# A change to a kernel

A Trainium2 kernel in raw Bass. Each change is traced through the code before it is run; then its result is given, and at the end why.

## The inputs

The reference program's inputs, by name, type and shape:

~~~text
L0_attn_x: float32 [4, 512, 128]
L0_attn_norm_w: float32 [128]
L0_attn_norm_b: float32 [128]
L0_attn_in_proj_w: float32 [772, 128]
L0_attn_conv_w: float32 [512, 4]
L0_attn_conv_b: float32 [512]
L0_attn_dt_bias: float32 [4]
L0_attn_A_log: float32 [4]
L0_attn_D: float32 [4]
L0_attn_rms_w: float32 [256]
L0_attn_out_proj_w: float32 [128, 256]
L0_ffn_gate_w: float32 [8, 128]
L0_ffn_w1: float32 [8, 128, 128]
L0_ffn_b1: float32 [8, 128]
L0_ffn_w2: float32 [8, 128, 128]
L0_ffn_b2: float32 [8, 128]
L0_ffn_w3: float32 [8, 128, 128]
L0_ffn_b3: float32 [8, 128]
L0_ffn_sw1: float32 [256, 128]
L0_ffn_sw2: float32 [256, 128]
L0_ffn_sw3: float32 [128, 256]
L0_c: float32 [4, 128]
L0_wmod: float32 [128, 768]
L1_attn_W_q: float32 [128, 128]
L1_attn_W_k: float32 [128, 128]
L1_attn_W_v: float32 [128, 128]
L1_attn_W_o: float32 [128, 128]
L1_ffn_Wr: float32 [128, 8]
L1_ffn_W1: float32 [8, 128, 512]
L1_ffn_W2: float32 [8, 512, 128]
L1_c: float32 [4, 128]
L1_wmod: float32 [128, 768]
~~~

## The kernel

This version passes the check below. Parts that the changes do not touch are left out, as marked.

~~~python
from contextlib import ExitStack
import concourse.bass as bass
from concourse import mybir
F32 = mybir.dt.float32
BF16 = mybir.dt.bfloat16
ALU = mybir.AluOpType
ACT = mybir.ActivationFunctionType
AX_X = mybir.AxisListType.X
P = 128
B, S, D = 4, 512, 128
TPB = S // P
NT = B * TPB
NTOK = B * S
EPS = 1e-5
DI, HEADS, HP = 256, 4, 64
# ... lines 16 to 18 left out
NH, DK = 16, 8
QG = NH // 4
PIECES = 6
# ... lines 22 to 36 left out
PACKS = {
# ... lines 38 to 55 left out
def adaln_kernel(nc, x_in, mod_in, mixw_in, moe0_in, attn_in, moe1_in, const_in, bconst_in, kones_in, out):
    with ExitStack() as ctx:
# ... lines 58 to 60 left out
        def sem(name):
            if name not in sems:
                sems[name] = ctx.enter_context(nc.semaphore(name))
            return sems[name]
        ps = ctx.enter_context(nc.psum_tensor("ps", [P, 8, 512], F32))
# ... lines 66 to 81 left out
        xn = rows[:, :, 0:D]
# ... lines 83 to 85 left out
        mod0 = sb("mod0", [P, B, 3 * D])
        mod1 = sb("mod1", [P, B, 4 * D])
# ... lines 88 to 90 left out
        ones = sb("ones", [P, P])
# ... lines 92 to 97 left out
        KAUG = ARENA - NH // 2 * S
        VA = KAUG - 2 * TPB * NH * 32
# ... lines 100 to 103 left out
            def take(self, n, dt=F32):
                words = n if dt == F32 else n // 2
                v = self.room[:, self.at:self.at + words]
                self.at += words
                assert self.at <= self.size, self.at
                return v if dt == F32 else v.bitcast(dt)
# ... lines 110 to 142 left out
        for name, (lo, hi) in off.items():
# ... lines 144 to 157 left out
        kaug = arena[:, KAUG:ARENA].bitcast(BF16).rearrange("p (k a t) -> p k a t", k=2, a=NH // 2)
        va = arena[:, VA:KAUG].rearrange("p (k t h d) -> p k t h d", k=2, t=TPB, h=NH)
        used = Area(packed["moe0"], offsets(PACKS["moe0"])[1])
        ropet = used.take(4 * S).rearrange("p (k t) -> p k t", k=4)
        qk = used.take(2 * S).rearrange("p (k t) -> p k t", k=2)
        junk = used.take(2 * S, BF16).rearrange("p (k t) -> p k t", k=2)
        pc = ar.take(6 * S, BF16).rearrange("p (a i t) -> p a i t", a=2, i=3)
        pt = ar.take(4 * 2 * S).rearrange("p (k a t) -> p k a t", k=4, a=2)
        mx = ar.take(2 * 16).rearrange("p (k q j) -> p k q j", k=2, q=4)
        mres = ar.take(16).rearrange("p (q j) -> p q j", q=4)
        mpc = ar.take(2 * 48, BF16).rearrange("p (k q j i) -> p k q j i", k=2, q=4, j=4)
        mT = ar.take(2 * S, BF16).rearrange("p (k t) -> p k t", k=2)
        used = Area(packed["mod"], offsets(PACKS["mod"])[1])
        ot = used.take(S)
# ... lines 172 to 178 stand in the diff
        xb = ar.take(NBLK * ROW).rearrange("p (j d) -> p j d", d=ROW)
        xT = ar.take(2 * P).rearrange("p (k s) -> p k s", k=2)
        gs = ar.take(2 * HID).rearrange("p (k h) -> p k h", k=2)
        w1 = ar.take(2 * HID).rearrange("p (k h) -> p k h", k=2)
        ys = ar.take(NBLK * D).rearrange("p (j d) -> p j d", d=D)
# ... lines 184 to 196 left out
        qkd = nc.dram_tensor("qk_parts", (B, 2, NH // 2, 2, PIECES, DK, S), BF16, kind="Internal").ap()
        block = ctx.enter_context(nc.Block())
        BLOCK_GROUPS = [slice(j, min(j + 6, NBLK)) for j in range(0, NBLK, 6)]
# ... lines 200 to 209 left out
        ]
        ring = []
        units, at_slot, maxima_done = [], [], [0]
        for slot in FIRST_PASS:
            at_slot.append(range(len(units), len(units) + len(slot)))
# ... lines 215 to 220 stand in the diff
            for j in range(5):
                ring_projection(b, j)
        for it in range(-2, 17):
            for i in range(8):
                if it + 2 < 16:
                    for n in at_slot[i]:
                        ring.append((("mx", it + 2, n), ("mx", 16 * (it + 2) + maxima_done[n + 1])))
                if i == 2 and 0 <= it + 1 < 16:
                    ring.append((("mT", it + 1), ("mT", it + 2)))
                if i == 3 and 0 <= it - 1:
                    ring.append((("oT", it - 1), ("at", it)))
# ... lines 232 to 253 stand in the diff
                    queue.wait_ge(sem(f"parts_out{a}"), 16 * PIECES * (b + 1))
                elif r.start == 0:
                    queue.wait_ge(sem("parts_late"), 2 * 16 * PIECES * (b - 1))
                aug = (qaug, kaug)[a]
                for hh in range(2):
                    queue.dma_start(aug[HALF * hh:HALF * hh + KR, b % 2, r, :],
                                    qkd[b, a, r, hh].rearrange("r c d t -> (c d) r t")).then_inc(sem(name), 16)
        @block.sync
        def _(sp):
            sp.dma_start(x[:, :, :], x_in).then_inc(sem("ld_x"), 16)
            sp.dma_start(packed["mod"][:, :], mod_in).then_inc(sem("ld_mod"), 16)
            sp.dma_start(packed["const"][:, :], const_in).then_inc(sem("ld_const"), 16)
            sp.dma_start(packed["mixw"][:, :], mixw_in).then_inc(sem("ld_mixw"), 16)
            sp.dma_start(bconst[:, :], bconst_in).then_inc(sem("ld_bconst"), 16)
            sp.dma_start(packed["moe0"][:, :], moe0_in).then_inc(sem("ld_moe0"), 16)
            sp.dma_start(packed["attn"][:, :], attn_in).then_inc(sem("ld_attn"), 16)
            sp.wait_ge(sem("pool_const"), 3)
            sp.dma_start(slots_x.rearrange("(j p) d -> p j d", p=P), zeros[:, :].unsqueeze(1)
                         .to_broadcast([P, NBLK, ROW])).then_inc(sem("slots_clear"), 16)
            sp.wait_ge(sem("x1"), NT)
            sp.dma_start(packed["moe1"][:, :], moe1_in).then_inc(sem("ld_moe1"), 16)
            for k in range(2):
                for hh in range(2):
                    sp.dma_start(kaug[HALF * hh + KR:HALF * hh + KM, k, :, :], kones_in)\
# ... lines 278 to 284 stand in the diff
                sp.wait_ge(sem("mT"), s + 1)
                b, g = divmod(s, QG)
                if g == 0 and b >= 2:
                    sp.wait_ge(sem("pv"), 4 * QG * (b - 1))
                for j in range(4):
                    lo = HALF * (j % 2) + KR
                    sp.dma_start(qaug[lo:lo + 3, b % 2, 2 * g + j // 2, :], mT[3 * j:3 * j + 3, s % 2, :])\
                        .then_inc(sem(f"m_rows{s % 2}"), 16)
            sp.wait_ge(sem("scattered"), 16 * NT)
            slots = slots_x.rearrange("(j p) d -> p j d", p=P)
            for c, js in enumerate(BLOCK_GROUPS):
                sp.dma_start(xb[:, js, :], slots[:, js, :]).then_inc(sem(f"ld_moe1_{c}"), 16)
            sp.wait_ge(sem("returned"), 16 * NBLK)
            for b in range(B):
                sp.dma_start(yt[:, TPB * b:TPB * (b + 1), :], tokens_y[1 + b * S:1 + (b + 1) * S, :]
                             .rearrange("(t p) d -> p t d", p=P)).then_inc(sem(f"ld_moe1_{b}"), 16)
            for b in (1, 0, 2, 3):
                if b == 0:
                    sp.wait_ge(sem("x4_0"), 1)
                else:
                    sp.wait_ge(sem("x4"), b)
                ts = slice(TPB * b, TPB * (b + 1))
                sp.dma_start(out[:, ts, :], x[:, ts, :]).then_inc(sem("stored"), 16)
            sp.wait_ge(sem("stored"), 16 * B)
# ... lines 309 to 315 left out
        def ln_rstd(pool, k, b):
            ts = slice(TPB * b, TPB * (b + 1))
            pool.wait_ge(sem("ln_moments"), NT * k + TPB * (b + 1))
            if k == 0:
                pool.tensor_scalar(nmean[:, ts], mv[:, k, ts, 0], -1.0, None, ALU.mult)
            pool.tensor_scalar(rs[:, k, ts], mv[:, k, ts, 1], EPS, None, ALU.add).then_inc(sem("ln_var"), 1)
            pool.wait_ge(sem("ln_var"), B * k + b + 1)
            pool.tensor_tensor(rs[:, k, ts], rs[:, k, ts], neghalf[:, ts], ALU.pow).then_inc(sem("ln_rstd"), 1)
        def ln_apply(v, k, src, dst, b):
            v.wait_ge(sem("ln_rstd"), B * k + b + 1)
            for t in range(TPB * b, TPB * (b + 1)):
                v.tensor_scalar(dst[:, t, :], src[:, t, :], mv[:, k, t, 0:1], rs[:, k, t:t + 1],
                                ALU.subtract, ALU.mult).then_inc(sem("ln_out"), 1)
        def combine(engine, b, weighted, done, n):
            ts = slice(TPB * b, TPB * (b + 1))
            engine.wait_ge(sem(f"ld_moe1_{b}"), 32)
            engine.tensor_tensor(yt[:, ts, :], yt[:, ts, :], gw[:, ts, :], ALU.mult).then_inc(sem(weighted), 1)
            engine.wait_ge(sem(weighted), n)
            engine.tensor_tensor(x[:, ts, :], x[:, ts, :], yt[:, ts, :], ALU.add).then_inc(sem(done), 1)
        @block.gpsimd
        def _(pool):
            pool.memset(neghalf[:, :], -0.5).then_inc(sem("pool_const"), 1)
            pool.memset(ones[:, :], 1.0).then_inc(sem("pool_const"), 1)
# ... lines 339 to 347 left out
            for i in range(NT + 3):
                if i < NT:
# ... lines 350 to 353 left out
                    x3 = xs[:, t, :].rearrange("p (h e) -> p h e", h=HEADS)
# ... lines 355 to 357 left out
                    pool.tensor_tensor(Dx[:, k], x3, w["D"].unsqueeze(2).to_broadcast([P, HEADS, HP]),
                                       ALU.mult).then_inc(sem("Dx"), 1)
# ... lines 360 to 363 left out
                    pool.tensor_tensor(Xd[:, k], X[:, k], L[:, k, :, P - 1:P].to_broadcast([P, HEADS, HP]),
                                       ALU.mult).then_inc(sem("Xd"), 1)
                if 0 <= i - 2 < NT:
                    t = i - 2
                    pool.wait_ge(sem("ssq"), t + 1)
                    pool.tensor_scalar(rr[:, t:t + 1], ssq[:, t:t + 1], 1.0 / DI, EPS, ALU.mult,
                                       ALU.add).then_inc(sem("msq"), 1)
# ... lines 371 to 373 left out
                if 0 <= i - 3:
                    t = i - 3
                    pool.wait_ge(sem("o_gated"), t + 1)
                    pool.tensor_tensor(x[:, t, :], x[:, t, :], o[:, t % 2, :], ALU.add).then_inc(sem("x1"), 1)
                if i >= 9 and i % TPB == 1:
                    ln_rstd(pool, 2, i // TPB - 2)
            ln_rstd(pool, 2, B - 1)
            pool.wait_ge(sem("ln_out"), 2 * NT + TPB * 2)
            pool.memset(wp[:, :, :].rearrange("p t r -> p (t r)").bitcast(F32), 0.0).then_inc(sem("wp_clear"), 1)
            for i in range(32):
                n, e = divmod(i, E0)
                ts = slice(n * S, (n + 1) * S)
# ... lines 386 to 388 left out
                elif e > 0:
                    pool.wait_ge(sem("yacc"), i)
                if e == 0 and n >= 2:
                    pool.tensor_copy(yacc[:, ts], pr[:, i % 2, :]).then_inc(sem("yacc"), 1)
                else:
                    pool.tensor_tensor(yacc[:, ts], yacc[:, ts], pr[:, i % 2, :], ALU.add).then_inc(sem("yacc"), 1)
                if 2 <= i < 10:
                    k, t = divmod(i - 2, TPB)
                    pool.memset(va[:, k, t, :, :], 0.0).then_inc(sem("va_clear"), 1)
# ... lines 398 to 403 stand in the diff
                if i >= 2:
                    pool.wait_ge(sem("parts"), i - 1)
                pool.tensor_tensor(qk[:, a, :], ropet[:, 2 * a, :], ropet[:, 2 * a + 1, :], ALU.add)\
                    .then_inc(sem("qk"), 1)
            def rest(i):
                a = i % 2
                pool.wait_ge(sem("part_hi"), i + 1)
                pool.tensor_tensor(qk[:, a, :], qk[:, a, :], pc[:, a, 0, :], ALU.subtract).then_inc(sem("res"), 1)
            def last_part(i):
                a = i % 2
                pool.wait_ge(sem("part_mid"), i + 1)
                pool.tensor_tensor(pc[:, a, 2, :], qk[:, a, :], pc[:, a, 1, :], ALU.subtract).then_inc(sem("parts"), 1)
            ln_rstd(pool, 3, 0)
            ln_rstd(pool, 3, 1)
            rotate(0)
            rotate(1)
            rest(0)
            rest(1)
            last_part(0)
# ... lines 423 to 447 stand in the diff
            pool.wait_ge(sem("h4"), B)
            pool.wait_ge(sem("slots_clear"), 16)
            for t in range(NT):
                pool.indirect_dma_start(out=slots_x[:, :], out_offset=bass.IndirectOffsetOnAxis(
                    ap=posu[:, t:t + 1], axis=0), in_=rows[:, t, :], in_offset=None).then_inc(sem("scattered"), 16)
# ... lines 453 to 461 left out
        def _(act):
            act.wait_ge(sem("ld_mod"), 16)
            act.activation(siluc[:, :], w["cT"], ACT.Silu).then_inc(sem("siluc"), 1)
            for b in range(2, B):
                act.wait_ge(sem("ln_rstd"), b + 1)
                for t in range(TPB * b, TPB * (b + 1)):
                    act.activation(h[:, t, :], x[:, t, :], ACT.Identity, bias=nmean[:, t:t + 1])\
                        .then_inc(sem("h_centered"), 1)
                for t in range(TPB * b, TPB * (b + 1)):
                    act.wait_ge(sem("h_centered"), t - 2 * TPB + 1)
                    act.activation(h[:, t, :], h[:, t, :], ACT.Identity, scale=rs[:, 0, t:t + 1])\
                        .then_inc(sem("h_normed"), 1)
            for b in range(B):
                act.wait_ge(sem("mod0_ps"), b + 1)
                act.activation(mod0[:, b, :], ps[:, 1 + b, 0:384], ACT.Identity).then_inc(sem("mod0"), 1)
            for b in range(B):
                act.wait_ge(sem("mod1_ps"), b + 1)
                act.activation(mod1[:, b, :], ps[:, MOD1_BANK[b], :], ACT.Identity).then_inc(sem("mod0"), 1)
# ... lines 480 to 486 left out
            def to_tokens(b):
                for c in range(3):
# ... lines 489 to 491 left out
                    ts = slice(TPB * b, TPB * (b + 1))
                    dst = xs[:, ts, c * P:(c + 1) * P] if c < 2 else Bt[:, ts, :]
                    act.activation(dst, src, ACT.Identity).then_inc(sem("xs_tok"), 1)
# ... lines 495 to 540 left out
            for i in range(NT + 2):
# ... lines 542 to 552 left out
                if 0 <= i - 2:
# ... lines 554 to 557 left out
                    act.activation(yT[:, k].rearrange("p a s -> p (a s)"), ps[:, 6, k * 256:(k + 1) * 256],
                                   ACT.Identity).then_inc(sem("yT"), 1)
# ... lines 560 to 581 left out
            for n in range(2):
                act.wait_ge(sem("z_acc"), 2 * (n + 1))
                act.activation(yacc[:, n * S:(n + 1) * S], ps[:, Z_BANK[n], :], ACT.Identity).then_inc(sem("z_sb"), 1)
            for i in range(32):
# ... lines 586 to 589 left out
                elif i == 0:
# ... lines 591 to 596 left out
                act.activation(s3[:, i % 2, :], ps[:, 4 + i % 2, :], ACT.Identity, bias=w["b3"][:, e:e + 1])\
# ... lines 598 to 600 left out
            def part_hi(b, a):
                act.wait_ge(sem("qk"), 2 * b + a + 1)
                if b == 3:
                    act.wait_ge(sem("parts_late"), 2 * 16 * PIECES)
                elif b >= 1:
                    act.wait_ge(sem(f"parts_out{a}"), 16 * PIECES * b)
                act.activation(pc[:, a, 0, :], qk[:, a, :], ACT.Identity).then_inc(sem("part_hi"), 1)
            def part_mid(b, a):
                act.wait_ge(sem("res"), 2 * b + a + 1)
                act.activation(pc[:, a, 1, :], qk[:, a, :], ACT.Identity).then_inc(sem("part_mid"), 1)
            def probs(u):
                kt = 3 - (u % 8) // 2
                n = S - kt * P
                k = u % 2
                act.wait_ge(sem("st_ps"), u + 1)
                if u >= 4:
# ... lines 617 to 622 stand in the diff
            part_mid(0, 0)
            part_mid(0, 1)
# ... lines 625 to 632 stand in the diff
                    if 0 <= it < 16:
                        probs(8 * it + i)
                    if i == 1 and it >= 1:
                        s = it - 1
                        act.wait_ge(sem("pv"), 4 * (s + 1))
                        if s >= 1:
                            act.wait_ge(sem("at"), s)
                        act.activation(ot[:, :], ps[:, 3, :], ACT.Identity).then_inc(sem("ot"), 1)
                    if i == 2 and 0 <= it + 1 < 16:
                        s = it + 1
                        k = ring_read(act, "mT", s)
                        if s >= 2:
                            act.wait_ge(sem(f"m_rows{s % 2}"), 64 * (s // 2))
                        act.activation(mT[0:12, s % 2, :], ps[0:12, k, 0:256].bitcast(BF16), ACT.Identity)\
                            .then_inc(sem("mT"), 1)
# ... lines 648 to 657 stand in the diff
            act.wait_ge(sem("top_diff"), 1)
            act.activation(rt[:, 10, :, 0], rt[:, 9, :, 0], ACT.Exp).then_inc(sem("top_exp"), 1)
            for j in range(NBLK):
                act.wait_ge(sem("p1_ps"), DENSE + j + 1)
                if j >= 2:
# ... lines 663 to 665 left out
        def _(v):
# ... lines 667 to 672 left out
            ln_apply(v, 0, x, h, 0)
            ln_apply(v, 0, x, h, 1)
            v.wait_ge(sem("modT_ps"), 1)
            n = [0]
            def step(ins):
                n[0] += 1
                ins.then_inc(sem("mod_step"), 1)
                v.wait_ge(sem("mod_step"), n[0])
            step(v.tensor_copy(modT[:, :, :, :].rearrange("p c l b -> p (c l b)"), ps[:, 0, 0:48]))
            g = modT[:, 2:6:3].rearrange("p i l b -> p i (l b)")
            step(v.tensor_scalar(guard_tmp[:, 0], g, 0.0, -0.5, ALU.is_ge, ALU.add))
            step(v.scalar_tensor_tensor(out=guard_tmp[:, 1], in0=g, scalar=-1.0, in1=g, op0=ALU.mult, op1=ALU.max))
            step(v.scalar_tensor_tensor(out=g, in0=guard_tmp[:, 1], scalar=0.25, in1=guard_tmp[:, 0], op0=ALU.max,
                                        op1=ALU.mult))
            v.tensor_scalar(g, g, 2.0, None, ALU.mult).then_inc(sem("modT"), 1)
            v.tensor_scalar(modT[:, 1:5:3], modT[:, 1:5:3], 1.0, None, ALU.add).then_inc(sem("modT"), 1)
            for i in range(B + 4):
                if i < B:
                    b, ts = i, slice(TPB * i, TPB * (i + 1))
                    if b < 2:
                        v.wait_ge(sem("ln_out"), TPB * (b + 1))
                    else:
                        v.wait_ge(sem("h_normed"), TPB * (b - 1))
                    v.wait_ge(sem("mod0"), b + 1)
                    v.tensor_tensor(h[:, ts, :], h[:, ts, :], mod0[:, b, D:2 * D].unsqueeze(1)
                                    .to_broadcast([P, TPB, D]), ALU.mult).then_inc(sem("h_scaled"), 1)
                if 0 <= i - 1 < B:
                    b, ts = i - 1, slice(TPB * (i - 1), TPB * i)
                    v.wait_ge(sem("h_scaled"), b + 1)
                    v.tensor_tensor(h[:, ts, :], h[:, ts, :], mod0[:, b, 0:D].unsqueeze(1)
                                    .to_broadcast([P, TPB, D]), ALU.add).then_inc(sem("h"), 1)
# ... lines 704 to 715 left out
            def softplus():
# ... lines 717 to 742 left out
                for m, ins in enumerate(chain):
                    v.wait_ge(sem("dt_step"), m + 1)
                    ins().then_inc(sem("dt_step"), 1)
# ... lines 746 to 776 left out
            for i in range(NT + 3):
# ... lines 778 to 802 left out
                if 0 <= i - 1 < NT and 0 < (i - 1) % TPB < TPB - 1:
# ... lines 804 to 808 left out
                    v.tensor_tensor(prev[:, k], prev[:, k], stp, ALU.add).then_inc(sem("prev"), 1)
# ... lines 810 to 813 left out
                if 0 <= t < NT:
# ... lines 815 to 821 left out
                    v.tensor_tensor(y3, yd, Dx[:, k], ALU.add).then_inc(sem("y_a"), 1)
                    if c > 0:
                        v.tensor_tensor(Yo[:, :, :], yo, bc(eact[:, 0, t, :]), ALU.mult).then_inc(sem("y_b"), 1)
                if u >= 0:
# ... lines 826 to 829 left out
                    v.scalar_tensor_tensor(out=o[:, l, :], in0=ps[:, 7, P * (1 + l):P * (2 + l)],
                                           scalar=rr[:, u:u + 1], in1=h[:, u, :], op0=ALU.mult,
                                           op1=ALU.add).then_inc(sem("o_sum"), 1)
                if 0 <= t < NT:
                    v.wait_ge(sem("y_a"), t + 1)
                    if c > 0:
                        v.wait_ge(sem("y_b"), 2 * (3 * b + c - 1) + 1)
                        v.tensor_tensor(y3, y3, Yo[:, :, :], ALU.add).then_inc(sem("y_b"), 1)
# ... lines 838 to 870 left out
            def rstep(ins):
                nr[0] += 1
                ins.then_inc(sem("route"), 1)
# ... lines 874 to 888 left out
            v.tensor_tensor(q[0], logits, bc8(one[2]), ALU.subtract).then_inc(sem("gate_shifted"), 1)
# ... lines 890 to 922 left out
            def product(i):
# ... lines 924 to 928 left out
                v.scalar_tensor_tensor(out=pr[:, i % 2, :], in0=ps[:, 6 + i % 2, :], scalar=w["b2"][:, e:e + 1],
                                       in1=s3[:, i % 2, :], op0=ALU.add, op1=ALU.mult).then_inc(sem("pr"), 1)
# ... lines 931 to 939 left out
            def rope(b, j):
                k = ring_read(v, "rope", b, j)
                if b >= 1:
                    v.wait_ge(sem("qk"), 2 * (b - 1) + j // 2 + 1)
                v.tensor_tensor(ropet[:, j, :], ps[:, k, :], w[("cos", "sin")[j % 2]], ALU.mult)\
                    .then_inc(sem("rope"), 1)
            def gated(n):
                ts = slice(n * S, (n + 1) * S)
                v.wait_ge(sem("yacc"), 8 * (n + 1))
                if n >= 2:
                    v.wait_ge(sem("z_acc"), 2 * (n + 1))
                    v.tensor_tensor(yacc[:, ts], yacc[:, ts], ps[:, Z_BANK[n], :], ALU.add).then_inc(sem("y0_sum"), 1)
# ... lines 952 to 954 left out
            def residual(n):
                tt = slice(TPB * n, TPB * (n + 1))
                v.wait_ge(sem("y0T_ps"), n + 1)
                v.tensor_tensor(x[:, tt, :], x[:, tt, :], ps[:, Y0T_BANK[n], :].rearrange("p (t d) -> p t d", t=TPB),
                                ALU.add).then_inc(sem("x2"), 1)
# ... lines 960 to 970 left out
            ln_apply(v, 3, x, xn, 0)
            for i in range(4):
                rope(0, i)
# ... lines 974 to 977 left out
            ln_apply(v, 3, x, xn, 1)
            def router_input(b, step):
                ts = slice(TPB * b, TPB * (b + 1))
                if step == 0:
                    v.wait_ge(sem("x3"), b + 1)
                    ln_stats(v, 4, x, b)
                elif step == 1:
                    ln_moments(v, 4, b)
                elif step == 2:
                    ln_apply(v, 4, x, xn, b)
                elif step == 3:
                    v.wait_ge(sem("ln_out"), NT * 3 + TPB * (b + 3))
                    v.tensor_tensor(xn[:, ts, :], xn[:, ts, :],
                                    mod1[:, b, 2 * D:3 * D].unsqueeze(1).to_broadcast([P, TPB, D]), ALU.mult)\
                        .then_inc(sem("h4_scaled"), 1)
                else:
                    v.wait_ge(sem("h4_scaled"), b + 1)
# ... lines 995 to 1007 stand in the diff
                    v.wait_ge(sem("m_parts"), 4 * (s - 1))
                col = 0
                for c, (qt, j) in enumerate(units[u]):
                    n = P * (qt + 1)
                    done = 16 * s + maxima_done[u] + c
                    if done >= 2:
                        v.wait_ge(sem("mx"), done - 1)
                    v.tensor_tensor_reduce(out=junk[:, done % 2, 0:n], in0=ps[:, k, col:col + n],
                                           in1=w["mask"][:, (3 - qt) * P:4 * P], scale=1.0, scalar=3 * NEG,
# ... lines 1017 to 1038 stand in the diff
                o4 = ps[:, k, :].rearrange("p (q j d) -> p q j d", q=4, j=4)
                if s >= 1:
                    v.wait_ge(sem("at"), s)
                v.reciprocal(rden[:, :, :], o4[:, :, :, DK]).then_inc(sem("rden"), 1)
                v.wait_ge(sem("rden"), s + 1)
                if g == 0 and b >= 1:
                    v.wait_ge(sem("aT"), b)
                v.tensor_tensor(at[:, :, 4 * g:4 * g + 4, :], o4[:, :, :, 0:DK],
                                rden[:, :, :].unsqueeze(3).to_broadcast([P, 4, 4, DK]), ALU.mult).then_inc(sem("at"), 1)
# ... lines 1048 to 1085 stand in the diff
            q[4] = logits
            first_of_largest(q[4], one[2], q[5], q[7], one[3])
            v.wait_ge(sem("rank_ps"), 1)
            d = [dp[:, i] for i in range(6)]
            flat = [dp[:, i].rearrange("p e t -> p (e t)") for i in range(6)]
            rank = ps[:, 7, 0:NT * E1].rearrange("p (e t) -> p e t", e=E1)
            rstep(v.tensor_copy(flat[0], ps[:, 7, NT * E1:2 * NT * E1]))
            rstep(v.tensor_tensor_scan(flat[1], w["segment"], flat[0], 0.0, ALU.mult, ALU.add))
            rstep(v.tensor_tensor(d[2], d[1][:, :, NT - 1:NT].to_broadcast([P, E1, NT]),
                                  w["full"].unsqueeze(1).to_broadcast([P, E1, NT]), ALU.is_gt))
            rstep(v.tensor_reduce(nblk[:, 0, :].unsqueeze(2), d[2], AX_X, ALU.add))
            rstep(v.tensor_tensor_scan(nblk[:, 1, :], ones[:, 0:E1], nblk[:, 0, :], 0.0, ALU.mult, ALU.add))
            rstep(v.tensor_tensor(nblk[:, 2, :], nblk[:, 1, :], nblk[:, 0, :], ALU.subtract))
            rstep(v.tensor_tensor(d[3], d[1], d[0], ALU.subtract))
            rstep(v.scalar_tensor_tensor(out=d[4], in0=nblk[:, 2, :].unsqueeze(2).to_broadcast([P, E1, NT]),
                                         scalar=float(P), in1=d[3], op0=ALU.mult, op1=ALU.add))
            rstep(v.tensor_tensor(d[4], d[4], rank, ALU.add))
            rstep(v.tensor_tensor(d[5], d[4], q[5].rearrange("p t e -> p e t"), ALU.mult))
            rstep(v.tensor_reduce(pos, d[5].rearrange("p e t -> p t e"), AX_X, ALU.add))
            v.tensor_scalar(posu[:, :], pos[:, :, 0], -1.0, None, ALU.add).then_inc(sem("posu"), 1)
            rstep(v.tensor_tensor(blk[:, :, :], nblk[:, 1, :].unsqueeze(1).to_broadcast([P, NBLK, E1]),
                                  w["block"].unsqueeze(2).to_broadcast([P, NBLK, E1]), ALU.is_le))
            rstep(v.tensor_reduce(blk1, blk[:, :, :], AX_X, ALU.add))
            v.tensor_scalar(expert_at[:, :], blk1[:, :, 0], float(E1 - 1), float(HID), ALU.min, ALU.mult)\
                .then_inc(sem("expert_at"), 1)
            rstep(v.scalar_tensor_tensor(out=q[6], in0=q[5], scalar=NEG, in1=q[4], op0=ALU.mult, op1=ALU.add))
            rstep(v.tensor_reduce(one[8], q[6], AX_X, ALU.max))
            v.tensor_tensor(rt[:, 9, :, 0], rt[:, 8, :, 0], rt[:, 2, :, 0], ALU.subtract).then_inc(sem("top_diff"), 1)
            v.wait_ge(sem("top_exp"), 1)
            rstep(v.tensor_scalar(rt[:, 11, :, 0], rt[:, 10, :, 0], 1.0, None, ALU.add))
# ... lines 1116 to 1146 left out
        def _(pe):
# ... lines 1148 to 1161 left out
            for b in range(B):
                if b == 3:
                    pe.wait_ge(sem("mod0"), 1)
# ... lines 1165 to 1168 left out
            def transposes(k, b, bank=6):
                pe.wait_ge(sem("ln_out"), NT * (k - 1) + TPB * (b + 3))
# ... lines 1171 to 1175 left out
            pe.wait_ge(sem("mod0"), 2 * B)
# ... lines 1177 to 1228 left out
            pe.matmul(ps[:, 3, 64:128], ones[:, :], a2, start=True, stop=True).then_inc(sem("acum_ps"), 1)
# ... lines 1230 to 1293 left out
            def router(k, weights, name):
                for b in range(B + 1):
                    if b < B:
                        if k == 4:
                            pe.wait_ge(sem("h4"), b + 1)
# ... lines 1299 to 1305 left out
            def shared_in(j, bank):
                n, i = divmod(j, 2)
                ts = slice(n * S, (n + 1) * S)
# ... lines 1309 to 1392 left out
            def project(b, j):
                k = ring_bank("rope", b, j)
                pe.wait_ge(sem("hT"), 2 * B + b + 1)
                pe.matmul(ps[:, k, :], w[("wq", "wqs", "wk", "wks")[j]], hT[:, b * S:(b + 1) * S], start=True,
                          stop=True).then_inc(sem("ring_ps"), 1)
# ... lines 1398 to 1414 left out
            pe.wait_ge(sem("ld_attn"), 16)
# ... lines 1416 to 1427 left out
            def scores(s, i):
                b, g = divmod(s, QG)
                if b >= 2 and i == 0:
                    pe.wait_ge(sem("aug_group"), 64 * (QG * (b - 2) + g + 1))
# ... lines 1432 to 1445 left out
            def maxima_T(s):
                pe.wait_ge(sem("m_parts"), 4 * (s + 1))
# ... lines 1448 to 1473 left out
            def weighted_values(m):
                s, i = divmod(m, 4)
                b, kt = s // QG, 3 - i
# ... lines 1477 to 1480 left out
                pe.wait_ge(sem("va"), b + 1)
                for j in range(4):
                    mm = pe.matmul(ps[32 * j:32 * j + 32, 3, kt * P:S], va[:, b % 2, kt, 4 * (s % QG) + j, :],
                                   pt[:, (2 * m + j // 2) % 4, j % 2, 0:n], start=(kt == 3), stop=True,
                                   skip_group_check=True)
                mm.then_inc(sem("pv"), 1)
            def o_T(s):
                pe.wait_ge(sem("ot"), s + 1)
                k = ring_bank("oT", s)
                for qt in range(4):
                    mm = pe.transpose(ps[:, k, qt * P:(qt + 1) * P], ot[:, qt * P:(qt + 1) * P], ident)
                mm.then_inc(sem("ring_ps"), 1)
            def a_T(b):
                pe.wait_ge(sem("at"), 4 * (b + 1))
                k = ring_bank("aT", b)
                for qt in range(4):
                    mm = pe.transpose(ps[:, k, qt * P:(qt + 1) * P], at[:, qt].rearrange("p h d -> p (h d)"), ident)
# ... lines 1498 to 1506 stand in the diff
                for j in range(4):
                    if b > 0:
                        project(b, j)
                project_values(b)
            for it in range(-2, 17):
# ... lines 1512 to 1514 left out
                for i in range(8):
# ... lines 1516 to 1522 left out
                    if i == 2 and 0 <= it + 1 < 16:
                        maxima_T(it + 1)
                    if i == 3 and 0 <= it - 1:
                        o_T(it - 1)
                    if i == 5 and it >= 4 and it % 4 == 0:
# ... lines 1528 to 1535 stand in the diff
            pe.wait_ge(sem("ld_moe1"), 16)
            router(4, w["wr"], "gate1_ps")
            pe.wait_ge(sem("route"), ROUTE1)
            hot = rt[:, 5].rearrange("p t e -> p e t")
            pe.matmul(ps[:, 7, 0:NT * E1], w["tri"], hot, start=True, stop=True)
            pe.matmul(ps[:, 7, NT * E1:2 * NT * E1], ones[:, :], hot, start=True, stop=True).then_inc(sem("rank_ps"), 1)
# ... lines 1542 to 1574 left out
def shape_constants():
    import numpy as np
    k = np.arange(P)
    pos = np.arange(S, dtype=np.float32)
    inv = np.float32(10000.0) ** (-np.arange(0, DK, 2, dtype=np.float32) / np.float32(DK))
    ang = (pos[:, None] * inv[None, :]).astype(np.float32)
    d = np.arange(P) % DK
    cos = np.cos(ang)[:, d // 2].T
    sin = np.sin(ang)[:, d // 2].T * np.where(d % 2 == 0, -1.0, 1.0)[:, None]
    mask = np.zeros((P, 4 * P), np.float32)
    mask[:, 3 * P:4 * P] = np.where(k[None, :] > k[:, None], NEG, 0.0)
    const = {
        "ident": np.eye(P), "tri": k[:, None] <= k[None, :], "after": k[:, None] > k[None, :],
        "cos": cos, "sin": sin, "iota": np.broadcast_to(8.0 - np.arange(8), (P, 8)), "mask": mask,
        "segment": np.broadcast_to(np.arange(NT * E1) % NT > 0, (P, NT * E1)),
        "full": np.broadcast_to(P * np.arange(NT), (P, NT)),
        "block": np.broadcast_to(np.arange(NBLK), (P, NBLK)),
        "number": 1 + k[:, None] + P * np.arange(NT)[None, :],
        "spare": 1 + NTOK + k[:, None] + P * np.arange(NBLK)[None, :],
    }
    sel0 = np.zeros((P, 8, P))
# ... lines 1596 to 1598 left out
    bconst = {
        "identb": np.eye(P),
        "causal": np.concatenate([np.where(k[None, :] > k[:, None] % HALF + HALF * qh, NEG, 0.0) for qh in range(2)],
                                 axis=1),
        "half": k[:, None] % HALF == np.arange(HALF)[None, :],
        "sel0": sel0.reshape(P, -1),
# ... lines 1605 to 1611 stand in the diff
    a = {k: np.asarray(v) for k, v in i.items()}
    def rows(v):
        return np.broadcast_to(v, (P, v.shape[-1]))
    def cols(v):
        return v.reshape(-1, P).T
    def experts(wt):
        return wt.transpose(2, 0, 1).reshape(P, -1)
    fields = {
        "cT": np.concatenate([a["L0_c"].T, a["L1_c"].T], axis=1),
# ... lines 1621 to 1637 left out
    swap = np.arange(P) ^ 1
# ... lines 1639 to 1662 left out
~~~

## The check

Each version is built for the chip and then run in the instruction-level simulator with its race detector on. The run must end, and the outputs must be finite and agree with the reference within bounds. A version can fail by a data race, a semaphore race, a deadlock, NaN or inf, wrong values, a read of memory that it has not written, or a refusal by the build. The simulator fills memory that was never written with NaN and refuses most reads of bytes that still belong to an earlier tile.

## Change 1, to the kernel above

~~~diff
--- before.py
+++ after.py
@@ -172,7 +172,7 @@
         rden = ar.take(16).rearrange("p (q j) -> p q j", q=4)
         at = ar.take(TPB * D).rearrange("p (q h d) -> p q h d", q=TPB, h=NH)
         aT = used.take(S)
-        ao = used.take(S)
+        wog = used.take(B * D).rearrange("p (b d) -> p b d", b=B)
         assert ar.at <= VA
         ar.at = later
         ar.take(12 * NT * 8)
@@ -215,6 +215,11 @@
             for parts in slot:
                 units.append(parts)
                 maxima_done.append(maxima_done[-1] + len(parts))
+        ROPE_AT = {(2, 0): 0, (2, 1): 1, (2, 2): 2, (2, 3): 2, (3, 0): 4, (3, 1): 5, (3, 2): 6, (3, 3): 6}
+        def ropes_at(it, i):
+            return [bj for bj, at_it in ROPE_AT.items() if at_it == it and i == (1 if bj[1] == 2 else 5)]
+        def parts_at(it):
+            return {3: (2, 0), 4: (2, 1), 7: (3, 0), 8: (3, 1)}.get(it + 1)
         def ring_projection(b, j):
             ring.append(((("rope", b, j), ("rope", 4 * b + j + 1)) if j < 4 else (("va", b), ("va", b + 1))))
         for b in (0, 1):
@@ -232,22 +237,21 @@
                 if i == 5 and it >= 4 and it % 4 == 0:
                     ring.append((("aT", it // 4 - 1), ("aT", it // 4)))
                 if i == 7 and it >= 4 and it % 4 == 0:
-                    ring.append((("ao", it // 4 - 1), ("ao", it // 4)))
-                if it in (2, 6) and i % 2 == 0:
-                    ring_projection((it + 6) // 4, i // 2)
+                    ring.append((("ao", it // 4 - 1), ("x3", it // 4)))
+                for b, j in ropes_at(it, i):
+                    ring_projection(b, j)
                 if it in (4, 8) and i == 6:
                     ring_projection((it + 4) // 4, 4)
         ring_at = {item: n for n, (item, _) in enumerate(ring)}
         def ring_read(engine, *item):
             engine.wait_ge(sem("ring_ps"), ring_at[item] + 1)
             return ring_at[item] % RING
-        def parts_out(queue, b, i):
-            for a in range(2):
-                queue.wait_ge(sem(("part_hi", "part_mid", "parts")[i]), 2 * b + a + 1)
-                for c in range(PIECES):
-                    if ((0, 0, 0, 1, 1, 2), (0, 1, 2, 0, 1, 0))[a][c] == i:
-                        queue.dma_start(qkd[b, a, :, :, c].rearrange("r h d t -> (r h) d t"), pc[:, a, i, :])\
-                            .then_inc(sem(f"parts_out{a}" if b < 2 else "parts_late"), 16)
+        def parts_out(queue, b, a, i):
+            queue.wait_ge(sem(("part_hi", "part_mid", "parts")[i]), 2 * b + a + 1)
+            for c in range(PIECES):
+                if ((0, 0, 0, 1, 1, 2), (0, 1, 2, 0, 1, 0))[a][c] == i:
+                    queue.dma_start(qkd[b, a, :, :, c].rearrange("r h d t -> (r h) d t"), pc[:, a, i, :])\
+                        .then_inc(sem(f"parts_out{a}" if b < 2 else "parts_late"), 16)
         def relayout(queue, name, b, r):
             for a in range(2):
                 if r.start == 0 and b < 2:
@@ -278,7 +282,8 @@
                         .then_inc(sem("aug_first0"), 16)
             for b in range(2):
                 for i in range(3):
-                    parts_out(sp, b, i)
+                    parts_out(sp, b, 0, i)
+                    parts_out(sp, b, 1, i)
                 relayout(sp, f"aug_first{b}", b, slice(0, 2))
                 relayout(sp, ("aug0", "aug_first1")[b], b, slice(2, 8))
             for s in range(NT):
@@ -398,6 +403,11 @@
                 elif i == 10:
                     pool.wait_ge(sem("va_clear"), 2 * TPB)
                     pool.memset(va[:, :, :, :, DK:DK + 1], 1.0).then_inc(sem("va_clear"), 1)
+                elif i == 11:
+                    pool.wait_ge(sem("ld_attn"), 16)
+                    pool.wait_ge(sem("mod0"), 2 * B)
+                    pool.tensor_tensor(wog[:, :, :], mod1[:, :, 0:D], w["wo"].unsqueeze(1).to_broadcast([P, B, D]),
+                                       ALU.mult).then_inc(sem("wog"), 1)
             def rotate(i):
                 a = i % 2
                 pool.wait_ge(sem("rope"), 2 * (i + 1))
@@ -423,25 +433,58 @@
             last_part(1)
             ln_rstd(pool, 3, 2)
             ln_rstd(pool, 3, 3)
-            for b in range(1, B):
-                rotate(2 * b)
-                rotate(2 * b + 1)
-                rest(2 * b)
-                rest(2 * b + 1)
-                if b >= 2:
-                    parts_out(pool, b, 0)
-                last_part(2 * b)
-                last_part(2 * b + 1)
-                if b >= 2:
-                    parts_out(pool, b, 1)
-                    parts_out(pool, b, 2)
-                    for g in range(QG):
-                        pool.wait_ge(sem("pv"), 4 * (QG * (b - 2) + g + 1))
-                        if b > 2 or g > 0:
-                            pool.wait_ge(sem("aug_group"), 64 * (QG * (b - 2) + g))
-                        relayout(pool, "aug_group", b, slice(2 * g, 2 * g + 2))
-                    ln_rstd(pool, 4, b - 2)
-            ln_rstd(pool, 4, B - 2)
+            def max_parts(s):
+                k = s % 2
+                pool.wait_ge(sem("mx"), 16 * (s + 1))
+                pool.tensor_copy(mpc[:, k, :, :, 0], mx[:, k]).then_inc(sem("m_parts"), 1)
+                pool.wait_ge(sem("m_parts"), 4 * s + 1)
+                pool.tensor_tensor(mres[:, :, :], mx[:, k], mpc[:, k, :, :, 0], ALU.subtract).then_inc(sem("m_parts"), 1)
+                pool.wait_ge(sem("m_parts"), 4 * s + 2)
+                pool.tensor_copy(mpc[:, k, :, :, 1], mres[:, :, :]).then_inc(sem("m_parts"), 1)
+                pool.wait_ge(sem("m_parts"), 4 * s + 3)
+                pool.tensor_tensor(mpc[:, k, :, :, 2], mres[:, :, :], mpc[:, k, :, :, 1], ALU.subtract)\
+                    .then_inc(sem("m_parts"), 1)
+            def router_input(b, step):
+                ts = slice(TPB * b, TPB * (b + 1))
+                if step == 0:
+                    ln_rstd(pool, 4, b)
+                    ln_apply(pool, 4, x, xn, b)
+                elif step == 1:
+                    pool.wait_ge(sem("ln_out"), NT * 3 + TPB * (b + 3))
+                    pool.tensor_tensor(xn[:, ts, :], xn[:, ts, :],
+                                       mod1[:, b, 2 * D:3 * D].unsqueeze(1).to_broadcast([P, TPB, D]), ALU.mult)\
+                        .then_inc(sem("h4_scaled"), 1)
+                else:
+                    pool.wait_ge(sem("h4_scaled"), b + 1)
+                    pool.tensor_tensor(xn[:, ts, :], xn[:, ts, :],
+                                       mod1[:, b, D:2 * D].unsqueeze(1).to_broadcast([P, TPB, D]), ALU.add)\
+                        .then_inc(sem("h4"), 1)
+            def late_relayout(b, g):
+                pool.wait_ge(sem("pv"), 4 * (QG * (b - 2) + g + 1))
+                if b > 2 or g > 0:
+                    pool.wait_ge(sem("aug_group"), 64 * (QG * (b - 2) + g))
+                relayout(pool, "aug_group", b, slice(2 * g, 2 * g + 2))
+            for stage in (rotate, rest, last_part):
+                stage(2)
+                stage(3)
+            for it in range(-1, 15):
+                max_parts(it + 1)
+                if it in (4, 5, 8, 9):
+                    late_relayout(2 if it < 8 else 3, 2 * (it % 4))
+                if parts_at(it):
+                    b, a = parts_at(it)
+                    rest(2 * b + a)
+                    parts_out(pool, b, a, 0)
+                    last_part(2 * b + a)
+                    parts_out(pool, b, a, 1)
+                    parts_out(pool, b, a, 2)
+                if it in (1, 2, 5, 6):
+                    rotate(2 * ((it + 7) // 4) + (it + 1) % 2)
+                if it in (4, 5, 8, 9):
+                    late_relayout(2 if it < 8 else 3, 2 * (it % 4) + 1)
+                if it in (6, 10, 14):
+                    for step in range(3):
+                        router_input(it // 4 - 1, step)
             ln_rstd(pool, 4, B - 1)
             pool.wait_ge(sem("posu"), 1)
             pool.wait_ge(sem("numbers"), 2)
@@ -617,6 +660,13 @@
                     act.wait_ge(sem("pv"), (u - 4) // 2 + 1)
                 act.activation(pt[:, u % 4, :, 0:n], ps[:, 4 + 2 * k:6 + 2 * k, 0:n], ACT.Exp,
                                scale=ATT_SCALE).then_inc(sem("probs"), 1)
+            def values(b):
+                k = ring_read(act, "va", b)
+                act.wait_ge(sem("va_clear"), 2 * TPB + 1)
+                if b >= 2:
+                    act.wait_ge(sem("pv"), 4 * QG * (b - 1))
+                act.activation(va[:, b % 2, :, :, 0:DK], ps[:, k, :].rearrange("p (t h d) -> p t h d", t=TPB, h=NH),
+                               ACT.Identity).then_inc(sem("va"), 1)
             hT_evac(3, 1, 1, 0, bank=4, sequences=range(0, 1))
             part_hi(0, 0)
             part_hi(0, 1)
@@ -625,8 +675,10 @@
             hT_evac(3, 1, 1, 0, bank=4, sequences=range(1, 2))
             for a in range(2):
                 part_hi(1, a)
+            values(0)
             for a in range(2):
                 part_mid(1, a)
+            values(1)
             hT_evac(3, 1, 1, 0, bank=4, sequences=range(2, B))
             for it in range(-2, 17):
                 for i in range(8):
@@ -648,10 +700,12 @@
                     if i == 5 and it >= 4 and it % 4 == 0:
                         k = ring_read(act, "aT", it // 4 - 1)
                         act.activation(aT[:, :], ps[:, k, :], ACT.Identity).then_inc(sem("aT"), 1)
-                    if it in (3, 7) and i in (1, 2):
-                        part_hi((it + 5) // 4, i - 1)
-                    if it in (3, 7) and i in (4, 5):
-                        part_mid((it + 5) // 4, i - 4)
+                    if parts_at(it) and i == 3:
+                        part_hi(*parts_at(it))
+                    if parts_at(it) and i == 5:
+                        part_mid(*parts_at(it))
+                    if it in (4, 8) and i == 6:
+                        values((it + 4) // 4)
             for b in range(B):
                 act.wait_ge(sem("xnT_ps"), B * 3 + b + 1)
                 act.activation(hT[:, b * S:(b + 1) * S], ps[:, 6 + b % 2, :], ACT.Identity).then_inc(sem("hT"), 1)
@@ -995,13 +1049,6 @@
                     v.tensor_tensor(xn[:, ts, :], xn[:, ts, :],
                                     mod1[:, b, D:2 * D].unsqueeze(1).to_broadcast([P, TPB, D]), ALU.add)\
                         .then_inc(sem("h4"), 1)
-            def values(b):
-                k = ring_read(v, "va", b)
-                v.wait_ge(sem("va_clear"), 2 * TPB + 1)
-                if b >= 2:
-                    v.wait_ge(sem("pv"), 4 * QG * (b - 1))
-                v.tensor_copy(va[:, b % 2, :, :, 0:DK], ps[:, k, :].rearrange("p (t h d) -> p t h d", t=TPB, h=NH))\
-                    .then_inc(sem("va"), 1)
             def maximum(s, u):
                 k = ring_read(v, "mx", s, u)
                 if u == 0 and s >= 2:
@@ -1017,22 +1064,6 @@
                                            op0=ALU.add, op1=ALU.max, accum_out=mx[:, s % 2, qt, j:j + 1])\
                         .then_inc(sem("mx"), 1)
                     col += n
-            def max_parts(s, step):
-                k = s % 2
-                if step == 0:
-                    v.wait_ge(sem("mx"), 16 * (s + 1))
-                else:
-                    v.wait_ge(sem("m_parts"), 4 * s + step)
-                if step == 0:
-                    ins = v.tensor_scalar(mpc[:, k, :, :, 0], mx[:, k], -1.0, None, ALU.mult)
-                elif step == 1:
-                    ins = v.scalar_tensor_tensor(out=mres[:, :, :], in0=mx[:, k], scalar=-1.0, in1=mpc[:, k, :, :, 0],
-                                                 op0=ALU.mult, op1=ALU.subtract)
-                elif step == 2:
-                    ins = v.tensor_copy(mpc[:, k, :, :, 1], mres[:, :, :])
-                else:
-                    ins = v.tensor_tensor(mpc[:, k, :, :, 2], mres[:, :, :], mpc[:, k, :, :, 1], ALU.subtract)
-                ins.then_inc(sem("m_parts"), 1)
             def o_norm(s):
                 b, g = divmod(s, QG)
                 k = ring_read(v, "oT", s)
@@ -1048,38 +1079,25 @@
             def attn_out(b):
                 k = ring_read(v, "ao", b)
                 tt = slice(TPB * b, TPB * (b + 1))
-                v.tensor_tensor(ao[:, :].rearrange("p (t d) -> p t d", t=TPB),
-                                ps[:, k, :].rearrange("p (t d) -> p t d", t=TPB),
-                                mod1[:, b, 0:D].unsqueeze(1).to_broadcast([P, TPB, D]), ALU.mult).then_inc(sem("ao"), 1)
-                v.wait_ge(sem("ao"), b + 1)
-                v.tensor_tensor(x[:, tt, :], x[:, tt, :], ao[:, :].rearrange("p (t d) -> p t d", t=TPB), ALU.add)\
+                v.tensor_tensor(x[:, tt, :], x[:, tt, :], ps[:, k, :].rearrange("p (t d) -> p t d", t=TPB), ALU.add)\
                     .then_inc(sem("x3"), 1)
-            for b in range(2):
-                for j in range(4):
-                    if b > 0:
-                        rope(b, j)
-                values(b)
+            for j in range(4):
+                rope(1, j)
             ln_apply(v, 3, x, xn, 2)
             ln_apply(v, 3, x, xn, 3)
             for it in range(-2, 17):
                 for i in range(8):
-                    if i < 2 and 0 <= it + 1 < 16:
-                        max_parts(it + 1, 2 * i)
                     if it + 2 < 16:
                         for u in at_slot[i]:
                             maximum(it + 2, u)
-                    if i < 2 and 0 <= it + 1 < 16:
-                        max_parts(it + 1, 2 * i + 1)
                     if i == 3 and 0 <= it - 1:
                         o_norm(it - 1)
                     if i == 7 and it >= 4 and it % 4 == 0:
                         attn_out(it // 4 - 1)
-                    if it in (2, 6) and i % 2 == 0:
-                        rope((it + 6) // 4, i // 2)
-                    if it in (4, 8) and i == 6:
-                        values((it + 4) // 4)
-                    if it >= 5 and it % 4 == 1 and 2 <= i < 7:
-                        router_input(it // 4 - 1, i - 2)
+                    for b, j in ropes_at(it, i):
+                        rope(b, j)
+                    if it >= 5 and it % 4 == 1 and i in (2, 4) and it < 17:
+                        router_input(it // 4 - 1, i // 2 - 1)
             for step in range(5):
                 router_input(B - 1, step)
             v.wait_ge(sem("gate1_ps"), 1)
@@ -1498,9 +1516,10 @@
                 mm.then_inc(sem("ring_ps"), 1)
             def attn_out(b):
                 pe.wait_ge(sem("aT"), b + 1)
+                pe.wait_ge(sem("wog"), 1)
                 k = ring_bank("ao", b)
                 for qt in range(4):
-                    mm = pe.matmul(ps[:, k, qt * P:(qt + 1) * P], aT[:, qt * P:(qt + 1) * P], w["wo"], start=True,
+                    mm = pe.matmul(ps[:, k, qt * P:(qt + 1) * P], aT[:, qt * P:(qt + 1) * P], wog[:, b, :], start=True,
                                    stop=True)
                 mm.then_inc(sem("ring_ps"), 1)
             for b in range(2):
@@ -1528,8 +1547,8 @@
                         a_T(it // 4 - 1)
                     if i == 7 and it >= 4 and it % 4 == 0:
                         attn_out(it // 4 - 1)
-                    if it in (2, 6) and i % 2 == 0:
-                        project((it + 6) // 4, i // 2)
+                    for b, j in ropes_at(it, i):
+                        project(b, j)
                     if it in (4, 8) and i == 6:
                         project_values((it + 4) // 4)
             pe.wait_ge(sem("probs"), 128)
@@ -1605,7 +1624,7 @@
     }
     fc = np.concatenate([np.asarray(const[n], np.float32) for n, _ in PACKS["const"]], axis=1)
     bc = np.concatenate([np.asarray(bconst[n], np.float32) for n, _ in BPACK], axis=1).astype(np.dtype("bfloat16"))
-    kones = np.ones((3, NH // 2, S), np.float32)
+    kones = np.full((3, NH // 2, S), -1.0, np.float32)
     return fc, bc, kones.astype(np.dtype("bfloat16"))
 def lay_out(i):
     import numpy as np
~~~

### Trace

**Step 1, hunks.**
- Area over `packed["mod"]`: `ao` (512 words) becomes `wog` (4·128 = 512 words).
- Ring plan: new `ROPE_AT`, `ropes_at`, `parts_at`. "ao" now releases on `x3`. Rope projections for b = 2, 3 move.
- `parts_out` takes `a`. SP calls it for a = 0, 1 at each i.
- Pool MoE0 loop, i == 11: writes `wog`, increments `wog`.
- Pool attention: `max_parts`, `router_input`, `late_relayout`, and a loop over it = -1..14. It touches `mx`, `mpc`, `mres`, `xn`, `qk`, `pc`, `qaug`, `kaug`.
- Act: new `values(b)` writing `va`. `values(0)` follows `part_hi(1, a)`, `values(1)` follows `part_mid(1, a)`, and later ones run at it 4, 8. `part_hi`/`part_mid` for b = 2, 3 move.
- DVE: `values` and `max_parts` removed, `attn_out` becomes one add, ropes and `router_input` calls move.
- PE: `attn_out` waits `wog` and uses `wog[:, b, :]`. `project` calls move.
- Host: `kones` becomes -1.

**Step 2, signs.** Before, `mpc` held the parts of -mx against rows of +1. Now `tensor_copy(mpc[..., 0], mx)` and `mres = mx - mpc0` give the parts of +mx against -1. Each product is the same, since rounding to bf16 is symmetric. Values agree.

**Step 3, `wog`.** It is `mod1[:, :, 0:D]` times `wo` broadcast over b. The old code multiplied output columns by the same row, so gating the columns of `wo` is equivalent. Is anything in `packed["mod"]` still read at i == 11? Pool waits `mod0` ≥ 2·4 = 8, so Act has evacuated all eight PE results. `ld_attn` ≥ 16 covers `wo`. The contents of that pack and any other overlay are on left-out lines. All operands are in SBUF, legal for Pool. PE waits `wog` ≥ 1.

**Step 4, `max_parts` on Pool.** For s = 0: wait `mx` ≥ 16, then `m_parts` 1, 2, 3, with the fourth increment giving 4. For s = 1 the write of `mres` follows `m_parts` ≥ 5, which includes the fourth increment of s = 0, so the old reader of `mres` is done. DVE's `maximum(2, 0)` waits `m_parts` ≥ 4, covering reuse of `mx[:, 0]`. `mpc[:, 0]` for s = 2: `mx` ≥ 48 follows PE's scores of s = 2, issued at it = 0, after `maxima_T(0)` at it = -1. Matmuls complete in program order on TensorE, so the slot is free.

**Step 5, late parts.** `rotate(4)` is at Pool it = 1: 2·(8//4)+0 = 4. It needs `rope` ≥ 10, and rope(2,0) and rope(2,1) come at it 0 and 1. `rotate(5)` at it 2, `rotate(6)` at it 5, `rotate(7)` at it 6. `part_hi(2,0)` at Act it 2 needs `qk` ≥ 5, given by `rotate(4)`. `part_hi(3,1)` waits `parts_late` ≥ 192 while b = 3, a = 0 transfers may add to it. Can they stand in for a missing one? No: `part_hi(3,0)` already waited 192, and the b = 3 transfers follow it. Late relayouts at it 4, 5, 8, 9 cover g = 0..3 for b = 2, then b = 3, with `pv` up to 16 and 32, available by then.

**Step 6, early ring.** The plan begins `for b in (0, 1): for j in range(5): ring_projection(b, j)`. Items: 0..3 rope(0,0..3), 4 va(0), 5..8 rope(1,0..3), 9 va(1). Releases: item 4 carries `("va", 1)`, item 7 carries `("rope", 7)`, item 8 `("rope", 8)`.

How many banks has the ring? `ring_read` returns `ring_at[item] % RING`, used directly as the index of `ps[:, k, :]`. Bank 3 holds the weighted values (`ps[32 * j:32 * j + 32, 3, ...]`) and `probs` reads banks 4 to 7. So RING can be at most 3. The definition of RING and the body of `ring_bank` are left out, but each ring entry stores its release so that PE can reuse a bank only after it. With 3 banks, item 7, rope(1,2), takes bank 7 % 3 = 1, the bank of item 4, va(0). PE must see `va` ≥ 1 before it writes there. With 2 banks, item 6 would already meet item 4.

**Step 7, who increments `va`.** Before, DVE ran `values(0)` directly after the four ropes of b = 0, with no dependence on b = 1. That block is removed, and the only increment is now in Act's `values`. Act's order in consecutive printed lines is:
- `for a in range(2): part_hi(1, a)`
- `values(0)`

`part_hi(1, 0)` waits `qk` ≥ 2·1+0+1 = 3. `part_hi(1, 1)` waits `qk` ≥ 4.

`qk` is incremented by Pool's `rotate(i)`. The third increment is `rotate(2)`, which waits `rope` ≥ 6. The fourth is `rotate(3)`, with `pool.wait_ge(sem("rope"), 2 * (i + 1))` = 8. DVE reaches 6 with rope(1,0) and rope(1,1), items 5 and 6. Their banks 2 and 0 were last held by items 2 and 3, released by `rope` 3 and 4. So `rotate(2)` and `part_hi(1, 0)` can pass.

DVE's seventh increment is `rope(1, 2)`. It calls `ring_read(v, "rope", 1, 2)`, waiting `ring_ps` ≥ 8, which needs PE's `project(1, 2)`. That one waits for `va` ≥ 1. The circle:
- PE `project(1, 2)` waits `va` ≥ 1;
- Act `values(0)` sits behind `part_hi(1, 1)`, waiting `qk` ≥ 4;
- Pool `rotate(3)` waits `rope` ≥ 8, with `rope` at 6;
- DVE `rope(1, 2)` waits for PE.

**Step 8, is there an escape?** Could another increment serve? `rope` stands at 4 after b = 0 and at 6 after rope(1,1). `qk` stands at 3. PE issues in program order and has nothing able to raise `va`. Act cannot skip its wait. RING = 4 would not help either, since item 8 would wait on item 4 and rope(1,3) is needed for 8. Were the release not awaited, item 7 would overwrite va(0) unread, which is also a failure. The cycle holds on every schedule.

**Step 9, the rest.** `values(1)` after `part_mid(1, 1)` needs only `res` ≥ 4, which the same block holds up. DVE `attn_out` reads one PSUM operand and increments `x3` once per b, matching the release `it // 4`. Pool's `router_input` steps wait on `ln_out` and `h4_scaled`.

**Step 10, weighing.** One fault was found, certain on every schedule and met before the attention loop starts. Bank reuse behind va(0) depends on Act, and Act waits for a projection behind that reuse. The forecast is a deadlock.

Verdict before the run: it deadlocks (chance of passing: 4 in 100).

### Result

The version deadlocked.

~~~text
DeadlockException: Deadlock detected!
simulate(): machine quiescent with 5 timeline(s) still parked — deadlock:
  Core 0: PE waits for ACT, ACT waits for PL, PL waits for DVE, DVE waits for PE.
  Core 0: PE is stuck at I-6193 (EventSemaphore, just before kernel.py:1414): va (Sem206) is 0 and must be >= 1. ACT I-1761 (Activation, kernel.py:668) would add 1, but comes 3 instructions after I-1757, where ACT is stuck; 3 more instructions would add to it.
  Core 0: ACT is stuck at I-1757 (EventSemaphore, just before kernel.py:650): qk (Sem157) is 3 and must be >= 4. PL I-658 (TensorTensor, kernel.py:416) would add 1, but comes 1 instruction after I-657, where PL is stuck; 4 more instructions would add to it.
  Core 0: PL is stuck at I-657 (EventSemaphore, just before kernel.py:416): rope (Sem156) is 6 and must be >= 8. DVE I-3567 (TensorTensor, kernel.py:998) would add 1, but comes 1 instruction after I-3566, where DVE is stuck; 9 more instructions would add to it.
  Core 0: DVE is stuck at I-3566 (EventSemaphore, just before kernel.py:998): ring_ps (Sem205) is 7 and must be >= 8. PE I-6194 (Matmult, kernel.py:1414) would add 1, but comes 1 instruction after I-6193, where PE is stuck; 212 more instructions would add to it.
  Core 0: SP is stuck at I-100 (DMACopy, kernel.py:253): part_hi (Sem112) is 3 and must be >= 4. ACT I-1758 (Activation, kernel.py:650) would add 1, but comes 1 instruction after I-1757, where ACT is stuck; 4 more instructions would add to it.
~~~

## Trying a fix

Step 7 found it: ACT waits for `qk` 4 before `values(0)`, PL for `rope` 8, DVE for `ring_ps` 8, PE for `va` 1. The repair must release `va(0)` before any wait that needs `project(1, 2)`, so `values(0)` belongs ahead of both `part_hi(1, a)` calls.

~~~diff
--- before.py
+++ after.py
@@ -674,7 +674,7 @@
             part_mid(0, 1)
             hT_evac(3, 1, 1, 0, bank=4, sequences=range(1, 2))
+            values(0)
             for a in range(2):
                 part_hi(1, a)
-            values(0)
             for a in range(2):
                 part_mid(1, a)
~~~

In the failed run `ring_ps` was already 7, so `values(0)` finds its 5 and raises `va`; then `rope` can reach 8. `values(1)` needs only Pool and Act stages that no longer wait on it. The risk is what the deadlock hid: the new order of Pool's loop, whose printed waits appear to close. A pass is likelier than not. Chance of passing: 77 in 100.

The patched version passed the check.

The run confirms the cure; the patched version was not run on a chip. "both `part_hi(1, a)` calls" is stricter than needed: only `part_hi(1, 1)` waits on the cycle. "`values(1)` needs only Pool and Act stages" is false: it also waits for `ring_ps` ≥ 10 from PE. Act's b = 1 high parts now come after `values(0)`, whose `ring_ps` ≥ 5 does not depend on them. The `wog` overlay, a guess at left-out lines, was not tested alone.

## Why change 1 failed

Each engine runs its stream in order, so an increment behind a blocked wait never arrives; the code and the message show it. Before the change DVE ran `values(0)` ahead of the b = 1 ropes, so the bank was free by then. The waits are part of the program, so a chip would hang too (not run).

The trace in hindsight. The forecast was right. Step 7 decided it, with step 6's ring items.

Step 7 is false where DVE ran `values(0)` "directly after the four ropes of b = 0": `ln_apply(v, 3, x, xn, 1)` stands between, waiting for `ln_rstd` ≥ 14.

Step 9 is false in that `values(1)` "needs only `res` ≥ 4": it also waits for `ring_ps` ≥ 10 and `va_clear` ≥ 9.

Step 6 rested on the left-out RING and `ring_bank`. The message settles that PE awaits `va` before the matmul that DVE needs, which fits three banks. Step 3 left the overlay of `wog` open; the patched version keeps it, and the check found no fault there.

To carry over. When the read that frees a shared PSUM ring bank moves to another engine, list every wait ahead of it in that engine's stream, and check that none depends on the ring item that reuses the bank, or on anything that the writing engine issues after that item.
